# A change to a kernel

A Trainium2 kernel in raw Bass. Each change is traced through the code before it is run; then its result is given, and at the end why.

## The inputs

The reference program's inputs, by name, type and shape:

~~~text
dense_ctx: float32 [512, 16]
ids: int32 [512, 32]
tbl_0: float32 [1000, 16]
tbl_1: float32 [1250, 16]
tbl_2: float32 [1000, 16]
tbl_3: float32 [125000, 16]
tbl_4: float32 [1000, 16]
tbl_5: float32 [1000, 16]
tbl_6: float32 [125000, 16]
tbl_7: float32 [12500, 16]
tbl_8: float32 [1250, 16]
tbl_9: float32 [1000, 16]
tbl_10: float32 [12500, 16]
tbl_11: float32 [125000, 16]
tbl_12: float32 [1000, 16]
tbl_13: float32 [12500, 16]
tbl_14: float32 [12500, 16]
tbl_15: float32 [12500, 16]
tbl_16: float32 [12500, 16]
tbl_17: float32 [1250, 16]
tbl_18: float32 [1000, 16]
tbl_19: float32 [1250, 16]
tbl_20: float32 [1000, 16]
tbl_21: float32 [1250, 16]
tbl_22: float32 [125000, 16]
tbl_23: float32 [1000, 16]
tbl_24: float32 [1000, 16]
tbl_25: float32 [1000, 16]
tbl_26: float32 [1250, 16]
tbl_27: float32 [12500, 16]
tbl_28: float32 [12500, 16]
tbl_29: float32 [12500, 16]
tbl_30: float32 [1250, 16]
tbl_31: float32 [125000, 16]
W_top1: float32 [272, 512]
b_top1: float32 [512]
W_top2: float32 [512, 256]
b_top2: float32 [256]
W_top3: float32 [256, 1]
L0_rec_W0: float32 [128, 1024]
L0_rec_b0: float32 [128]
L0_rec_W1: float32 [128, 2048]
L0_rec_b1: float32 [128]
L0_rec_W2: float32 [128, 2048]
L0_rec_b2: float32 [128]
~~~

## The kernel

This version passes the check below. Lines that stand in the diff are not repeated here, as marked.

~~~python
# ... lines 1 to 4 stand in the diff
FIELDS, EMBED, BATCH = 32, 16, 512
HALF = 64
ROWS = 32
CHUNKS = BATCH // ROWS
N = ROWS * EMBED
GATHERS = FIELDS * ROWS // P
GROUP = 4
TILES = FIELDS * HALF // P
GROUPS = TILES // GROUP
# ... lines 14 to 21 stand in the diff
F32R = mybir.dt.float32r
I32 = mybir.dt.int32
U32 = mybir.dt.uint32
# ... lines 25 to 53 stand in the diff
    return tiles.rearrange("p t o -> p (t o)")
def dlrm_tower(nc, idx_in, row0_in, ident_in, signs_in, columns_in, table, dense, w_cin, w_top1, w_top2, out):
    with ExitStack() as ctx:
        def sb(name, shape, dt=F32):
            return ctx.enter_context(nc.sbuf_tensor(name, shape, dt))
        def psum(name):
            return ctx.enter_context(nc.psum_tensor(name, [P, N], F32))
        def sem(name):
            return ctx.enter_context(nc.semaphore(name))
        x_dram = nc.dram_tensor("x_scratch", (2, 2 * FIELDS, N), F32, kind="Internal").ap()
        idx = sb("idx", [P, CHUNKS * GATHERS], I32)
        row0 = sb("row0", [P, CHUNKS * GATHERS], I32)
        rows_all = sb("rows_all", [P, CHUNKS * GATHERS], I32)
        rows_now = sb("rows_now", [P, 2, GATHERS], I32)
        ident = sb("ident", [P, P])
        signs = sb("signs", [P, 2])
        gathered = sb("gathered", [P, 2, GATHERS, EMBED])
        x_t = sb("x_t", [P, P])
        x_pair = sb("x_pair", [P, 2, TILES, N])
        x_rep = sb("x_rep", [P, N])
        x_rot = sb("x_rot", [P, GROUP, N])
        x_half = sb("x_half", [P, N])
        z = sb("z", [P, Z_SLOTS, GROUP, N])
        z_high = sb("z_high", [P, PAIR_SLOTS, 2, N], F32R)
        z_low = sb("z_low", [P, PAIR_SLOTS, 2, N], F32R)
        zl_full = sb("zl_full", [P, N])
        zl_high = sb("zl_high", [P, N], F32R)
        zl_parts = sb("zl_parts", [P, N], F32R)
        w_sym = sb("w_sym", [P, GROUP + 1, FIELDS, GROUP])
        w_direct = sb("w_direct", [P, TILES, P])
        w_high = sb("w_high", [P, GROUP + TILES, P], F32R)
        w_low = sb("w_low", [P, GROUP + TILES, P], F32R)
        wl_high = sb("wl_high", [P, P], F32R)
        wl_parts = sb("wl_parts", [P, P], F32R)
        columns = sb("columns", [P, 11])
        bias, bt1, bt2, wt3 = columns[:, 0:3], columns[:, 3:7], columns[:, 7:9], columns[:, 9:11]
        kept01 = sb("kept01", [P, 2, N])
        kept2 = sb("kept2", [P, N])
        sum01 = sb("sum01", [P, BATCH])
        sum2 = sb("sum2", [P, BATCH])
        dense_rows = sb("dense_rows", [P, BATCH // P, EMBED])
        dense_t = sb("dense_t", [EMBED, BATCH])
        wt1 = sb("wt1", [P, 2, 512])
        wt1_dense = sb("wt1_dense", [EMBED, 512])
        wt2 = sb("wt2", [P, 4, 256])
        result = sb("result", [1, BATCH])
        hid1 = x_pair[:, 0, 0:4, :]
        hid2 = x_pair[:, 0, 4:6, :]
        w_raw = [x_pair[:, 1, 4 * i:4 * i + 4, :].rearrange("p t n -> p (t n)") for i in range(4)]
        w0_wide = w_raw[2].rearrange("p (f g) -> p f g", f=FIELDS)
        w0_tall = w_raw[3].rearrange("p (f g) -> p f g", g=FIELDS)
        acc0, acc1, acc2 = psum("acc0"), psum("acc1"), psum("acc2")
        h1 = psum("h1")
        h2 = [psum("h2_even"), psum("h2_odd")]
        x_bank = psum("x_bank")
        spare = psum("spare")
        w_bank = [spare, h2[1]]
        top_bank = [h1, h2[0], x_bank, spare]
        idx_here, w0_here, w1_here, w2_here = sem("idx_here"), sem("w0_here"), sem("w1_here"), sem("w2_here")
        ident_here, small_here, top_here = sem("ident_here"), sem("small_here"), sem("top_here")
        wide_made = sem("wide_made")
        rows_made, rows_copied = sem("rows_made"), sem("rows_copied")
        sym_made, w_turned, w_rounded, w_ready = sem("sym_made"), sem("w_turned"), sem("w_rounded"), sem("w_ready")
        w_copied = sem("w_copied")
        dense_here, dense_turned, dense_ready = sem("dense_here"), sem("dense_turned"), sem("dense_ready")
        gather_done = [sem("gather_even"), sem("gather_odd")]
        x_turned, x_copied, x_stored, x0_here = sem("x_turned"), sem("x_copied"), sem("x_stored"), sem("x0_here")
        xp_here = [[sem(f"xp_here_{b}_{k}") for k in range(GROUPS)] for b in range(2)]
# ... lines 122 to 128 stand in the diff
        top1_done, hid1_ready = sem("top1_done"), sem("hid1_ready")
        top2_done, hid2_ready, top3_done = sem("top2_done"), sem("hid2_ready"), sem("top3_done")
        result_ready, out_stored = sem("result_ready"), sem("out_stored")
        def at(first, per_iteration, turn):
            return first if turn is None else first + turn * (2 * per_iteration)
        def all_iterations(eng, iteration):
            for c in range(FIRST):
                iteration(c, None)
            with eng.Fori(0, TURNS) as turn:
                iteration(FIRST, turn)
                iteration(FIRST + 1, turn)
            for c in range(FIRST + 2 * TURNS, CHUNKS + 1):
                iteration(c, None)
        block = ctx.enter_context(nc.Block())
        @block.sync
        def _(sp):
            sp.dma_start(idx[:], idx_in).then_inc(idx_here, 16)
            sp.dma_start(row0[:], row0_in).then_inc(idx_here, 16)
            w0 = w_cin[0].rearrange("o (f g) -> o f g", g=FIELDS)
            for half in range(2):
                sp.dma_start(w0_tall[:, half * FIELDS:(half + 1) * FIELDS, :], w0).then_inc(w0_here, 16)
            sp.dma_start(w_raw[0], w_cin[1]).then_inc(w1_here, 16)
            sp.dma_start(w_raw[1], w_cin[2]).then_inc(w2_here, 16)
            def store_x(c, turn):
                sp.wait_ge(x_copied, at(c + 1, 1, turn))
                for half in range(2):
                    rows = x_dram[c % 2, half * FIELDS:(half + 1) * FIELDS, :]
                    sp.dma_start(rows.rearrange("(q j) (e b) -> (j e) q b", j=GATHERS, b=ROWS),
                                 x_t[:].rearrange("p (q b) -> p q b", b=ROWS)).then_inc(x_stored, 16)
            def load_x0(c, turn):
                sp.wait_ge(x_stored, at(32 * (c + 1), 32, turn))
                x = x_dram[c % 2]
                wide = [FIELDS, GROUP, N]
                sp.dma_start(x_rep[:], x[0:FIELDS].unsqueeze(1).to_broadcast(wide)).then_inc(x0_here, 16)
                for j in range(GROUP):
                    rotated = bass.AP(x.tensor, x.offset + GROUP * j * N, [[N, FIELDS], [N, GROUP], [1, N]])
                    sp.dma_start(x_rot[:, j, :], rotated).then_inc(x0_here, 16)
                sp.dma_start(x_half[:], x[ROT:ROT + FIELDS].unsqueeze(1).to_broadcast(wide)).then_inc(x0_here, 16)
            def load_pair(c, k):
                src = x_dram[c % 2, 2 * GROUP * k:2 * GROUP * (k + 1), :].rearrange("(t a) n -> a t n", a=2)
                for a in range(2):
                    sp.dma_start(x_pair[HALF * a:HALF * (a + 1), c % 2, GROUP * k:GROUP * (k + 1), :],
                                 src[a:a + 1].to_broadcast([HALF, GROUP, N])).then_inc(xp_here[c % 2][k], 16)
            store_x(0, None)
            load_x0(0, None)
            for k in range(GROUPS):
                load_pair(0, k)
            store_x(1, None)
            load_x0(1, None)
            sp.wait_ge(w_turned, W_LOTS)
# ... lines 179 to 185 stand in the diff
                    if k == 2 and c + 2 < CHUNKS:
                        load_x0(c + 2, turn)
                    if c and c + 1 < CHUNKS:
                        sp.wait_ge(z_made, at(used[k], STEPS, turn))
                        load_pair(c + 1, k)
            all_iterations(sp, iteration)
            sp.wait_ge(result_ready, 1)
            sp.dma_start(out.rearrange("b o -> o b"), result[:]).then_inc(out_stored, 16)
            sp.wait_ge(out_stored, 16)
        @block.gpsimd
        def _(pool):
            def copy_rows(c, turn):
                first = c * GATHERS if turn is None else turn * (2 * GATHERS) + c * GATHERS
                nc.gpsimd.tensor_copy(rows_now[:, c % 2, :],
                                      rows_all[:, bass.ds(first, GATHERS)]).then_inc(rows_copied, 1)
                pool.wait_ge(rows_copied, at(c + 1, 1, turn))
            def gather(c, j):
                pool.indirect_dma_start(
                    gathered[:, c % 2, j, :], None, table,
                    bass.IndirectOffsetOnAxis(ap=rows_now[:, c % 2, j:j + 1].bitcast(U32), axis=0),
                ).then_inc(gather_done[c % 2], 16)
            pool.wait_ge(rows_made, 1)
            for c in range(3):
                if c == 2:
                    pool.wait_ge(x_turned, 1)
                copy_rows(c, None)
# ... lines 212 to 225 stand in the diff
            all_iterations(pool, iteration)
        @block.vector
        def _(dve):
            dve.wait_ge(idx_here, 32)
            nc.vector.tensor_tensor(rows_all[:], idx[:], row0[:], ALU.add).then_inc(rows_made, 1)
            def diagonals(raw, first, dims):
                return bass.AP(raw.tensor, raw.offset + first, [list(raw.ap[0])] + dims)
            wide, tall = 2 * FIELDS, FIELDS
            nc.vector.memset(w_sym[:, GROUP], 0.0).then_inc(sym_made, 1)
            dve.wait_ge(wide_made, 2)
            nc.vector.tensor_tensor(
                w_sym[:, 0:GROUP],
                diagonals(w0_wide, 0, [[GROUP, GROUP], [wide + 1, FIELDS], [1, GROUP]]),
                diagonals(w0_tall, 0, [[GROUP * tall, GROUP], [tall + 1, FIELDS], [tall, GROUP]]),
                ALU.add).then_inc(sym_made, 1)
            dve.wait_ge(sym_made, 2)
            nc.vector.tensor_copy(w_sym[:, 0, :, 0], diagonals(w0_wide, 0, [[wide + 1, FIELDS]])).then_inc(sym_made, 1)
            nc.vector.tensor_tensor(
                w_sym[:, GROUP, 0:ROT, 0:3],
                diagonals(w0_wide, ROT, [[wide + 1, ROT], [0, 3]]),
                diagonals(w0_tall, ROT * tall, [[tall + 1, ROT], [0, 3]]),
                ALU.add).then_inc(sym_made, 1)
            dve.wait_ge(small_here, 16 * SMALL)
            for u in range(W_LOTS):
                dve.wait_ge(w_rounded, u + 1)
                if u == 1:
                    op = nc.vector.scalar_tensor_tensor(out=wl_parts[:], in0=wl_high[:].bitcast(F32),
                                                        scalar=signs[:, 1:2], in1=w_bank[1][:, 0:P],
                                                        op0=ALU.mult, op1=ALU.add)
                else:
                    first, n, column = split_weights(u)
                    op = nc.vector.tensor_tensor(flat(w_low[:, first:first + n]), w_bank[u % 2][:, column:],
                                                 flat(w_high[:, first:first + n]).bitcast(F32), ALU.subtract)
# ... lines 259 to 312 stand in the diff
            nc.vector.tensor_copy(result[:], acc2[0:1, :]).then_inc(result_ready, 1)
        @block.scalar
        def _(act):
            act.dma_start(ident[:], ident_in).then_inc(ident_here, 16)
            smalls = [(signs[:], signs_in), (columns[:], columns_in)]
            assert len(smalls) == SMALL
            for dst, src in smalls:
                act.dma_start(dst, src).then_inc(small_here, 16)
            act.dma_start(dense_rows[:], dense.rearrange("(t p) e -> p t e", p=P)).then_inc(dense_here, 16)
            act.wait_ge(w0_here, 32)
# ... lines 323 to 329 stand in the diff
                else:
                    first, n, column = split_weights(u)
                    if column:
                        nc.scalar.activation(flat(w_direct[:, 2 * (u - 2):2 * (u - 1)]), w_bank[u % 2][:, 0:column],
# ... lines 334 to 355 stand in the diff
            def layer_out(layer, chunk, pairs, turn):
                act.wait_ge(pairs_used, at(pairs, SPLITS, turn))
                if layer == 2:
                    relu(kept2[:], acc2, 2).then_inc(kept2_out, 1)
                    return
                acc, h, ready, out_sem = ((acc0, h1, h1_ready, kept0_out),
                                          (acc1, h2[chunk % 2], h2_ready, kept1_out))[layer]
                relu(h[0:HALF, :], acc, layer, 1)
# ... lines 364 to 392 stand in the diff
            assert len(tops) == TOPS
            for dst, src in tops:
                act.dma_start(dst, src).then_inc(top_here, 16)
            all_iterations(act, iteration)
            act.wait_ge(sum2_made, CHUNKS - 1)
            layer_out(2, CHUNKS - 1, SPLITS * CHUNKS, None)
            act.wait_ge(top_here, 16 * TOPS)
            for m in range(4):
                act.wait_ge(top1_done, m + 1)
                nc.scalar.activation(hid1[:, m, :], top_bank[m][:], ACT.Relu, bias=bt1[:, m:m + 1]).then_inc(hid1_ready, 1)
            for m in range(2):
                act.wait_ge(top2_done, m + 1)
                nc.scalar.activation(hid2[:, m, :], (acc0, acc1)[m][:], ACT.Relu, bias=bt2[:, m:m + 1]).then_inc(hid2_ready, 1)
        @block.tensor
        def _(pe):
            def turn_x(c, turn):
                pe.wait_ge(gather_done[c % 2], at(16 * GATHERS * (c // 2 + 1), 8 * GATHERS, turn))
                if c:
                    pe.wait_ge(x_copied, at(c, 1, turn))
                nc.tensor.transpose(x_bank[:, 0:P], gathered[:, c % 2].rearrange("p j e -> p (j e)"),
# ... lines 413 to 418 stand in the diff
                    pe.wait_ge(w1_here, 16)
                elif u == 6:
                    pe.wait_ge(w2_here, 16)
                if u >= 2:
                    pe.wait_ge(w_ready, u - 1)
                if u < 2:
                    flat_sym = w_sym[:].rearrange("o j f i -> o (j f i)")
                    tiles = [flat_sym[:, t * P:(t + 1) * P] for t in (range(GROUP) if u == 0 else [GROUP])]
                else:
                    layer, k = divmod(u - 2, GROUPS)
                    tiles = [w_raw[layer][:, t * P:(t + 1) * P] for t in range(GROUP * k, GROUP * (k + 1))]
# ... lines 430 to 475 stand in the diff
                        top1_first()
            def top1_first():
                pe.wait_ge(top_here, 16 * TOPS)
                pe.wait_ge(dense_ready, 1)
                pe.wait_ge(sum01_made, CHUNKS)
                pe.wait_ge(x_copied, CHUNKS)
                for m in range(4):
                    cols = slice(m * P, (m + 1) * P)
# ... lines 484 to 492 stand in the diff
                                 start=False, stop=True).then_inc(top1_done, 1)
            for k in range(4):
                pe.wait_ge(hid1_ready, k + 1)
                for m in range(2):
                    op = nc.tensor.matmul((acc0, acc1)[m][:], wt2[:, k, m * P:(m + 1) * P], hid1[:, k, :],
                                          start=k == 0, stop=k == 3)
                    if k == 3:
                        op.then_inc(top2_done, 1)
            for k in range(2):
                pe.wait_ge(hid2_ready, k + 1)
                op = nc.tensor.matmul(acc2[0:1, :], wt3[:, k:k + 1], hid2[:, k, :], start=k == 0, stop=k == 1)
            op.then_inc(top3_done, 1)
def kernel(**inputs):
    import concourse.bacc as bacc
    import numpy as np
    from concourse.bass_utils import run_bass_kernel_spmd
    tables = [np.asarray(inputs[f"tbl_{f}"]) for f in range(FIELDS)]
    first = np.concatenate([[0], np.cumsum([t.shape[0] for t in tables])[:-1]]).astype(np.int32)
    lay = lambda a: np.ascontiguousarray(
        a.reshape(CHUNKS, ROWS, P // ROWS, GATHERS).transpose(2, 1, 0, 3).reshape(P, CHUNKS * GATHERS))
    signs = np.zeros((P, 2), np.float32)
    signs[1::GROUP, 0] = -1.0
    signs[2::GROUP, 1] = -1.0
    arrays = {
        "idx": lay(np.asarray(inputs["ids"])),
        "row0": lay(np.broadcast_to(first, (BATCH, FIELDS))),
        "ident": np.eye(P, dtype=np.float32),
        "signs": signs,
        "table": np.concatenate(tables, axis=0),
        "dense_ctx": np.asarray(inputs["dense_ctx"]),
    }
    for i in range(3):
        arrays[f"W{i}"] = np.asarray(inputs[f"L0_rec_W{i}"])
    for name in ("W_top1", "W_top2"):
        arrays[name] = np.asarray(inputs[name])
    per_row = [inputs[name] for name in ("L0_rec_b0", "L0_rec_b1", "L0_rec_b2", "b_top1", "b_top2", "W_top3")]
    arrays["columns"] = np.concatenate([np.asarray(a).reshape(-1, P) for a in per_row], axis=0).T
    arrays = {f"in_{name}": np.ascontiguousarray(a) for name, a in arrays.items()}
    nc = bacc.Bacc("TRN2", target_bir_lowering=False, num_devices=1)
    ap = {name[3:]: nc.dram_tensor(name, a.shape, mybir.dt.from_np(a.dtype), kind="ExternalInput").ap()
          for name, a in arrays.items()}
    out = nc.dram_tensor("out", (BATCH, 1), F32, kind="ExternalOutput").ap()
    dlrm_tower(nc, ap["idx"], ap["row0"], ap["ident"], ap["signs"], ap["columns"], ap["table"], ap["dense_ctx"],
               [ap[f"W{i}"] for i in range(3)], ap["W_top1"], ap["W_top2"], out)
    return run_bass_kernel_spmd(nc, [arrays], core_ids=[0]).results[0]["out"]
~~~

## The check

Each version is built for the chip and then run in the instruction-level simulator with its race detector on. The run must end, and the outputs must be finite and agree with the reference within bounds. A version can fail by a data race, a semaphore race, a deadlock, NaN or inf, wrong values, a read of memory that it has not written, or a refusal by the build. The simulator fills memory that was never written with NaN and refuses most reads of bytes that still belong to an earlier tile.

## Change 1, to the kernel above

~~~diff
--- before.py
+++ after.py
@@ -1,4 +1,5 @@
 from contextlib import ExitStack
+from dataclasses import dataclass
 import concourse.bass as bass
 from concourse import mybir
 P = 128
@@ -14,8 +15,12 @@
 ROT = FIELDS // 2
 Z_SLOTS, PAIR_SLOTS = 3, 5
 W_LOTS = 2 + 2 * GROUPS
+X_LOT = 4
 X0_LOADS, SMALL, TOPS = GROUP + 2, 2, 3
-STEPS, SPLITS, POOLED = 2 * GROUPS + 1, 2 * GROUPS + 2, 2 * GROUPS
+DVE_SPLITS = {(2, 3)}
+STEPS, DIRECTS, SPLITS = 2 * GROUPS + 1, 2 * GROUPS, 2 * GROUPS + 2
+DVES = 2 + len(DVE_SPLITS)
+POOLS = SPLITS - DVES
 FIRST = 2
 TURNS = (CHUNKS - 4 - FIRST + 1) // 2
 F32 = mybir.dt.float32
@@ -25,29 +30,38 @@
 ALU = mybir.AluOpType
 ACT = mybir.ActivationFunctionType
 AX = mybir.AxisListType
-assert N == 512 and TILES == 16 and GROUPS == 4 and STEPS % Z_SLOTS == 0 and SPLITS % PAIR_SLOTS == 0
-def steps(c):
-    layers = [1] * (c < CHUNKS) + [0] * (c + 1 < CHUNKS) + [2] * (c >= 1)
-    if c == 0:
-        g, s, p = 1, 2, 0
-    elif c < CHUNKS:
-        g, s, p = STEPS * c - 3, SPLITS * c - 2, POOLED * c - 4
-    else:
-        g, s, p = STEPS * c - 4, SPLITS * c - 4, POOLED * c - 4
-    out = []
-    for layer in layers:
-        for k in range(1 if layer == 0 else GROUPS):
-            out.append((layer, k, g, s, p))
-            g, s, p = g + 1, s + (2 if layer == 0 else 1), p + (layer != 0)
-    return out
-def pairs_through(g):
-    last = STEPS * (CHUNKS - 1) - 3
-    if g < 3:
-        return 2 + g
-    if g < last:
-        c, k = divmod(g + 3, STEPS)
-        return SPLITS * c - 2 + k + 1 + (k >= GROUPS)
-    return SPLITS * (CHUNKS - 1) - 2 + g - last + 1
+assert N == 512 and TILES == 16 and GROUPS == 4 and STEPS % Z_SLOTS == 0 and 2 * SPLITS % PAIR_SLOTS == 0
+@dataclass
+class Step:
+    layer: int
+    chunk: int
+    k: int
+    group: int
+    split: int
+    direct: int
+    pool: int
+    dve: int
+    @property
+    def by_pool(self):
+        return self.layer != 0 and (self.layer, self.k) not in DVE_SPLITS
+    @property
+    def splits(self):
+        return 2 if self.layer == 0 else 1
+def plan():
+    counts, iterations = [1, 2, 0, 0, 2], []
+    for c in range(CHUNKS + 1):
+        layers = [(1, c)] * (c < CHUNKS) + [(0, c + 1)] * (c + 1 < CHUNKS) + [(2, c - 1)] * (c >= 1)
+        iterations.append([])
+        for layer, chunk in layers:
+            for k in range(1 if layer == 0 else GROUPS):
+                step = Step(layer, chunk, k, *counts)
+                iterations[-1].append(step)
+                more = (1, step.splits, layer != 0, step.by_pool, 0 if step.by_pool else step.splits)
+                counts = [a + b for a, b in zip(counts, more)]
+    return iterations
+START = Step(0, 0, 0, 0, 0, 0, 0, 0)
+PLAN = plan()
+BY_GROUP = {step.group: step for steps in PLAN for step in steps} | {0: START}
 def split_weights(u):
     return (0, GROUP, 0) if u == 0 else (GROUP + 2 * (u - 2), 2, 2 * P)
 def flat(tiles):
@@ -122,7 +136,7 @@
         z_made, last_made = sem("z_made"), sem("last_made")
         high_made, last_high = sem("high_made"), sem("last_high")
         low_dve, low_pool, last_parts = sem("low_dve"), sem("low_pool"), sem("last_parts")
-        pairs_used = sem("pairs_used")
+        pairs_used, direct_used = sem("pairs_used"), sem("direct_used")
         h1_ready, h2_ready = sem("h1_ready"), sem("h2_ready")
         kept0_out, kept1_out, kept2_out = sem("kept0_out"), sem("kept1_out"), sem("kept2_out")
         sum01_made, sum2_made = sem("sum01_made"), sem("sum2_made")
@@ -179,7 +193,7 @@
             for k in range(GROUPS):
                 load_pair(1, k)
             def iteration(c, turn):
-                used = {k: g + 1 for layer, k, g, _, _ in steps(c) if layer == 2}
+                used = {step.k: step.group + 1 for step in PLAN[c] if step.layer == 2}
                 if c + 2 < CHUNKS:
                     store_x(c + 2, turn)
                 for k in range(GROUPS):
@@ -212,14 +226,15 @@
                 for j in range(GATHERS):
                     gather(c, j)
             def iteration(c, turn):
-                split = [(g, s) for layer, _, g, s, _ in steps(c) if layer]
+                split = [step for step in PLAN[c] if step.by_pool]
                 if c + 3 < CHUNKS:
                     pool.wait_ge(x_turned, at(c + 2, 1, turn))
                     copy_rows(c + 3, turn)
-                for n, (g, s) in enumerate(split):
-                    pool.wait_ge(high_made, at(s + 1, SPLITS, turn))
-                    nc.gpsimd.tensor_tensor(z_low[:, s % PAIR_SLOTS], z[:, g % Z_SLOTS, 2:4],
-                                            z_high[:, s % PAIR_SLOTS].bitcast(F32), ALU.subtract).then_inc(low_pool, 1)
+                for n, step in enumerate(split):
+                    pool.wait_ge(high_made, at(step.split + 1, SPLITS, turn))
+                    slot = step.split % PAIR_SLOTS
+                    nc.gpsimd.tensor_tensor(z_low[:, slot], z[:, step.group % Z_SLOTS, 2:4],
+                                            z_high[:, slot].bitcast(F32), ALU.subtract).then_inc(low_pool, 1)
                     if c + 3 < CHUNKS:
                         for j in range(n * GATHERS // len(split), (n + 1) * GATHERS // len(split)):
                             gather(c + 3, j)
@@ -259,54 +274,63 @@
                 op.then_inc(w_ready, 1)
             dve.wait_ge(dense_turned, 1)
             nc.vector.tensor_copy(dense_t[:], w_bank[0][0:EMBED, :]).then_inc(dense_ready, 1)
-            def layer0_products(chunk, g, turn):
-                dve.wait_ge(x0_here, at(X0_LOADS * 16 * (chunk + 1), X0_LOADS * 16, turn))
-                nc.vector.tensor_tensor(z[:, g % Z_SLOTS], x_rep[:].unsqueeze(1).to_broadcast([P, GROUP, N]),
+            def free_slot(step, turn):
+                if step.group < Z_SLOTS:
+                    return
+                last = BY_GROUP[step.group - Z_SLOTS]
+                if last.layer:
+                    dve.wait_ge(direct_used, at(last.direct + 1, DIRECTS, turn))
+                if last.by_pool:
+                    dve.wait_ge(low_pool, at(last.pool + 1, POOLS, turn))
+            def products0(step, turn):
+                dve.wait_ge(x0_here, at(X0_LOADS * 16 * (step.chunk + 1), X0_LOADS * 16, turn))
+                nc.vector.tensor_tensor(z[:, step.group % Z_SLOTS], x_rep[:].unsqueeze(1).to_broadcast([P, GROUP, N]),
                                         x_rot[:], ALU.mult).then_inc(z_made, 1)
                 nc.vector.tensor_tensor(zl_full[:], x_rep[:], x_half[:], ALU.mult).then_inc(last_made, 1)
-            def layer0_low(chunk, g, s, turn):
-                for pair in range(2):
-                    dve.wait_ge(high_made, at(s + pair + 1, SPLITS, turn))
-                    nc.vector.tensor_tensor(z_low[:, (s + pair) % PAIR_SLOTS], z[:, g % Z_SLOTS, 2 * pair:2 * pair + 2],
-                                            z_high[:, (s + pair) % PAIR_SLOTS].bitcast(F32),
-                                            ALU.subtract).then_inc(low_dve, 1)
-                dve.wait_ge(last_high, at(chunk + 1, 1, turn))
-                nc.vector.scalar_tensor_tensor(out=zl_parts[:], in0=zl_high[:].bitcast(F32), scalar=signs[:, 0:1],
-                                               in1=zl_full[:], op0=ALU.mult, op1=ALU.add).then_inc(last_parts, 1)
-            def hidden_products(layer, chunk, k, g, turn):
-                if layer == 1:
+            def products(step, turn):
+                chunk, k = step.chunk, step.k
+                if step.layer == 1:
                     dve.wait_ge(xp_here[chunk % 2][k], at(32 * (chunk // 2 + 1), 16, turn))
                 if k == 0:
-                    dve.wait_ge(h1_ready if layer == 1 else h2_ready, at(chunk + 1, 1, turn))
-                h = h1 if layer == 1 else h2[chunk % 2]
-                nc.vector.tensor_tensor(z[:, g % Z_SLOTS], h[:].unsqueeze(1).to_broadcast([P, GROUP, N]),
+                    dve.wait_ge(h1_ready if step.layer == 1 else h2_ready, at(chunk + 1, 1, turn))
+                h = h1 if step.layer == 1 else h2[chunk % 2]
+                nc.vector.tensor_tensor(z[:, step.group % Z_SLOTS], h[:].unsqueeze(1).to_broadcast([P, GROUP, N]),
                                         x_pair[:, chunk % 2, GROUP * k:GROUP * (k + 1), :],
                                         ALU.mult).then_inc(z_made, 1)
+            def low_parts(step, turn):
+                for i in range(step.splits):
+                    s = step.split + i
+                    tiles = slice(2 * i, 2 * i + 2) if step.layer == 0 else slice(2, 4)
+                    dve.wait_ge(high_made, at(s + 1, SPLITS, turn))
+                    nc.vector.tensor_tensor(z_low[:, s % PAIR_SLOTS], z[:, step.group % Z_SLOTS, tiles],
+                                            z_high[:, s % PAIR_SLOTS].bitcast(F32), ALU.subtract).then_inc(low_dve, 1)
+                if step.layer == 0:
+                    dve.wait_ge(last_high, at(step.chunk + 1, 1, turn))
+                    nc.vector.scalar_tensor_tensor(out=zl_parts[:], in0=zl_high[:].bitcast(F32),
+                                                   scalar=signs[:, 0:1], in1=zl_full[:],
+                                                   op0=ALU.mult, op1=ALU.add).then_inc(last_parts, 1)
             def sum_components(chunk, turn, kept, total, ready, made):
                 dve.wait_ge(ready, at(chunk + 1, 1, turn))
                 first = chunk * ROWS if turn is None else turn * (2 * ROWS) + chunk * ROWS
                 nc.vector.tensor_reduce(total[:, bass.ds(first, ROWS)], kept.rearrange("p (e b) -> p b e", b=ROWS),
                                         AX.X, ALU.add).then_inc(made, 1)
             def iteration(c, turn):
-                todo = steps(c)
                 behind = None
-                for n, (layer, k, g, s, _) in enumerate(todo):
-                    if g >= Z_SLOTS:
-                        dve.wait_ge(pairs_used, at(pairs_through(g - Z_SLOTS), SPLITS, turn))
-                    if layer == 0:
-                        layer0_products(c + 1, g, turn)
-                        behind = g, s
-                    else:
-                        hidden_products(layer, c + 1 - layer, k, g, turn)
-                    if behind and (layer or n + 1 == len(todo)):
-                        layer0_low(c + 1, *behind, turn)
-                        behind = None
+                last = len(PLAN[c]) - 1
+                for n, step in enumerate(PLAN[c]):
+                    free_slot(step, turn)
+                    (products if step.layer else products0)(step, turn)
+                    if behind:
+                        low_parts(behind, turn)
+                    behind = None if step.by_pool else step
+                    if n == last and behind:
+                        low_parts(behind, turn)
                     if n == 1 and c >= 1:
                         sum_components(c - 1, turn, kept01[:, (c - 1) % 2], sum01, kept1_out, sum01_made)
-                    if n == min(GROUPS, len(todo) - 1) and c >= 2:
+                    if n == min(5, last) and c >= 2:
                         sum_components(c - 2, turn, kept2[:], sum2, kept2_out, sum2_made)
-            layer0_products(0, 0, None)
-            layer0_low(0, 0, 0, None)
+            products0(START, None)
+            low_parts(START, None)
             all_iterations(dve, iteration)
             sum_components(CHUNKS - 1, None, kept2[:], sum2, kept2_out, sum2_made)
             dve.wait_ge(top3_done, 1)
@@ -323,7 +347,14 @@
             for half in range(2):
                 nc.scalar.activation(w0_wide[:, :, half * FIELDS:(half + 1) * FIELDS], w0_tall[:, 0:FIELDS, :],
                                      ACT.Copy).then_inc(wide_made, 1)
+            def copy_x(c, turn):
+                act.wait_ge(x_turned, at(c + 1, 1, turn))
+                if c:
+                    act.wait_ge(x_stored, at(32 * c, 32, turn))
+                nc.scalar.activation(x_t[:], x_bank[:, 0:P], ACT.Copy).then_inc(x_copied, 1)
             for u in range(W_LOTS):
+                if u == X_LOT:
+                    copy_x(0, None)
                 act.wait_ge(w_turned, u + 1)
                 if u == 1:
                     op = nc.scalar.activation(wl_high[:], w_bank[1][:, 0:P], ACT.Copy)
@@ -334,22 +365,18 @@
                                              ACT.Copy).then_inc(w_copied, 1)
                     op = nc.scalar.activation(flat(w_high[:, first:first + n]), w_bank[u % 2][:, column:], ACT.Copy)
                 op.then_inc(w_rounded, 1)
-            def copy_x(c, turn):
-                act.wait_ge(x_turned, at(c + 1, 1, turn))
-                if c:
-                    act.wait_ge(x_stored, at(32 * c, 32, turn))
-                nc.scalar.activation(x_t[:], x_bank[:, 0:P], ACT.Copy).then_inc(x_copied, 1)
-            def round_pair(g, s, first, turn):
-                act.wait_ge(z_made, at(g + 1, STEPS, turn))
-                if s >= PAIR_SLOTS:
-                    act.wait_ge(pairs_used, at(s - PAIR_SLOTS + 1, SPLITS, turn))
-                nc.scalar.activation(z_high[:, s % PAIR_SLOTS], z[:, g % Z_SLOTS, first:first + 2],
-                                     ACT.Copy).then_inc(high_made, 1)
-            def round_layer0(chunk, g, s, turn):
-                round_pair(g, s, 0, turn)
-                round_pair(g, s + 1, 2, turn)
-                act.wait_ge(last_made, at(chunk + 1, 1, turn))
-                nc.scalar.activation(zl_high[:], zl_full[:], ACT.Copy).then_inc(last_high, 1)
+            def high_parts(step, turn):
+                act.wait_ge(z_made, at(step.group + 1, STEPS, turn))
+                for i in range(step.splits):
+                    s = step.split + i
+                    tiles = slice(2 * i, 2 * i + 2) if step.layer == 0 else slice(2, 4)
+                    if s >= PAIR_SLOTS:
+                        act.wait_ge(pairs_used, at(s - PAIR_SLOTS + 1, SPLITS, turn))
+                    nc.scalar.activation(z_high[:, s % PAIR_SLOTS], z[:, step.group % Z_SLOTS, tiles],
+                                         ACT.Copy).then_inc(high_made, 1)
+                if step.layer == 0:
+                    act.wait_ge(last_made, at(step.chunk + 1, 1, turn))
+                    nc.scalar.activation(zl_high[:], zl_full[:], ACT.Copy).then_inc(last_high, 1)
             def relu(dst, acc, layer, half=None):
                 rows = slice(None) if half is None else slice(HALF * half, HALF * (half + 1))
                 return nc.scalar.activation(dst, acc[rows, :], ACT.Relu, bias=bias[rows, layer:layer + 1])
@@ -364,29 +391,24 @@
                 relu(h[HALF:P, :], acc, layer, 1).then_inc(ready, 1)
                 relu(kept01[HALF * layer:HALF * (layer + 1), chunk % 2], acc, layer, 0).then_inc(out_sem, 1)
             def iteration(c, turn):
-                todo = steps(c)
-                ends = {layer: s + (2 if layer == 0 else 1) for layer, _, _, s, _ in todo}
-                for n, (layer, _, g, s, _) in enumerate(todo):
-                    if n == 2 and c >= 2:
-                        layer_out(2, c - 2, todo[0][3], turn)
-                    if n == 6:
+                ends = {step.layer: step.split + step.splits for step in PLAN[c]}
+                for n, step in enumerate(PLAN[c]):
+                    if n == 3 and c >= 2:
+                        layer_out(2, c - 2, PLAN[c][0].split, turn)
+                    if n == 7:
                         layer_out(1, c, ends[1], turn)
                         if c + 2 < CHUNKS:
                             copy_x(c + 2, turn)
-                    if n == 7 and 0 in ends:
+                    if n == 8:
                         layer_out(0, c + 1, ends[0], turn)
-                    if layer == 0:
-                        round_layer0(c + 1, g, s, turn)
-                    else:
-                        round_pair(g, s, 2, turn)
+                    high_parts(step, turn)
                 if c == 0:
                     layer_out(1, 0, ends[1], None)
                     copy_x(2, None)
                     layer_out(0, 1, ends[0], None)
-            copy_x(0, None)
             act.wait_ge(small_here, 16 * SMALL)
-            round_layer0(0, 0, 0, None)
-            layer_out(0, 0, 2, None)
+            high_parts(START, None)
+            layer_out(0, 0, START.splits, None)
             copy_x(1, None)
             tops = [(wt1[:], w_top1[0:2 * P, :].rearrange("(k p) n -> p k n", p=P)), (wt1_dense[:], w_top1[2 * P:, :]),
                     (wt2[:], w_top2.rearrange("(k p) n -> p k n", p=P))]
@@ -413,6 +435,8 @@
                                     ident[:]).then_inc(x_turned, 1)
             pe.wait_ge(ident_here, 16)
             for u in range(W_LOTS):
+                if u == X_LOT:
+                    turn_x(0, None)
                 if u == 0:
                     pe.wait_ge(sym_made, 4)
                 elif u == 2:
@@ -430,46 +454,49 @@
                 for i, tile in enumerate(tiles):
                     op = nc.tensor.transpose(w_bank[u % 2][:, i * P:(i + 1) * P], tile, ident[:])
                 op.then_inc(w_turned, 1)
-            turn_x(0, None)
             pe.wait_ge(dense_here, 16)
             pe.wait_ge(w_ready, W_LOTS - 1)
             for i in range(BATCH // P):
                 op = nc.tensor.transpose(w_bank[0][0:EMBED, i * P:(i + 1) * P], dense_rows[:, i, :], ident[:])
             op.then_inc(dense_turned, 1)
-            def direct_pair(acc, w, zs, start=False):
+            acc = [acc0, acc1, acc2]
+            def direct_pair(step, turn):
+                if step.k == 0 and step.chunk:
+                    pe.wait_ge(kept1_out if step.layer == 1 else kept2_out, at(step.chunk, 1, turn))
+                pe.wait_ge(z_made, at(step.group + 1, STEPS, turn))
+                lot = GROUPS * (step.layer - 1) + step.k
                 for i in range(2):
-                    nc.tensor.matmul(acc[:], w[:, i], zs[:, i], start=start and i == 0, stop=False)
-            def split_pair(acc, w_tile, s, start=False, stop=False):
-                slot = s % PAIR_SLOTS
-                for part, (w, zs) in enumerate(((w_high, z_high), (w_low, z_high), (w_high, z_low))):
-                    for i in range(2):
-                        op = nc.tensor.matmul(acc[:], w[:, w_tile + i], zs[:, slot, i],
-                                              start=start and part == i == 0, stop=stop and part == 2 and i == 1)
-                op.then_inc(pairs_used, 1)
-            def layer0(chunk, s, turn):
-                if chunk:
-                    pe.wait_ge(kept0_out, at(chunk, 1, turn))
-                for pair in range(2):
-                    pe.wait_ge(low_dve, at(2 * chunk + pair + 1, 2, turn))
-                    if pair == 1:
-                        pe.wait_ge(last_parts, at(chunk + 1, 1, turn))
+                    op = nc.tensor.matmul(acc[step.layer][:], w_direct[:, 2 * lot + i], z[:, step.group % Z_SLOTS, i],
+                                          start=step.k == i == 0, stop=False)
+                op.then_inc(direct_used, 1)
+            def split_pairs(step, turn):
+                if step.layer == 0 and step.chunk:
+                    pe.wait_ge(kept0_out, at(step.chunk, 1, turn))
+                for pair in range(step.splits):
+                    if step.by_pool:
+                        pe.wait_ge(low_pool, at(step.pool + 1, POOLS, turn))
+                    else:
+                        pe.wait_ge(low_dve, at(step.dve + pair + 1, DVES, turn))
+                    if step.layer == 0 and pair == 1:
+                        pe.wait_ge(last_parts, at(step.chunk + 1, 1, turn))
                         nc.tensor.matmul(acc0[:], wl_parts[:], zl_parts[:], start=False, stop=False)
-                    split_pair(acc0, 2 * pair, s + pair, start=pair == 0, stop=pair == 1)
-            def hidden(layer, chunk, k, g, s, p, turn):
-                acc = acc1 if layer == 1 else acc2
-                if k == 0 and chunk:
-                    pe.wait_ge(kept1_out if layer == 1 else kept2_out, at(chunk, 1, turn))
-                lot = GROUPS * (layer - 1) + k
-                pe.wait_ge(z_made, at(g + 1, STEPS, turn))
-                direct_pair(acc, w_direct[:, 2 * lot:2 * lot + 2], z[:, g % Z_SLOTS, 0:2], start=k == 0)
-                pe.wait_ge(low_pool, at(p + 1, POOLED, turn))
-                split_pair(acc, GROUP + 2 * lot, s, stop=k + 1 == GROUPS)
+                    slot = (step.split + pair) % PAIR_SLOTS
+                    tile = 2 * pair if step.layer == 0 else GROUP + 2 * (GROUPS * (step.layer - 1) + step.k)
+                    first = step.layer == pair == 0
+                    last = pair == 1 or step.k + 1 == GROUPS
+                    for part, (w, zs) in enumerate(((w_high, z_high), (w_low, z_high), (w_high, z_low))):
+                        for i in range(2):
+                            op = nc.tensor.matmul(acc[step.layer][:], w[:, tile + i], zs[:, slot, i],
+                                                  start=first and part == i == 0, stop=last and part == 2 and i == 1)
+                    op.then_inc(pairs_used, 1)
             def iteration(c, turn):
-                for n, (layer, k, g, s, p) in enumerate(steps(c)):
-                    if layer == 0:
-                        layer0(c + 1, s, turn)
-                    else:
-                        hidden(layer, c + 1 - layer, k, g, s, p, turn)
+                behind = PLAN[c - 1][-1] if c else None
+                for n, step in enumerate(PLAN[c]):
+                    if step.layer:
+                        direct_pair(step, turn)
+                    if behind:
+                        split_pairs(behind, turn)
+                    behind = step
                     if n == 3 and c + 2 < CHUNKS:
                         turn_x(c + 2, turn)
                     if n == 2 and c == CHUNKS:
@@ -484,9 +511,10 @@
                     nc.tensor.matmul(top_bank[m][:], wt1_dense[:, cols], dense_t[:], start=True, stop=False)
                     nc.tensor.matmul(top_bank[m][:], wt1[:, 0, cols], sum01[:], start=False, stop=False)
             pe.wait_ge(w_ready, W_LOTS)
-            layer0(0, 0, None)
+            split_pairs(START, None)
             turn_x(1, None)
             all_iterations(pe, iteration)
+            split_pairs(PLAN[CHUNKS][-1], None)
             pe.wait_ge(sum2_made, CHUNKS)
             for m in range(4):
                 nc.tensor.matmul(top_bank[m][:], wt1[:, 1, m * P:(m + 1) * P], sum2[:],
~~~

### Trace

1. Hunks in order.
- Import `dataclass`.
- Constants: `X_LOT = 4`, `DVE_SPLITS`, `DIRECTS`, `DVES`, `POOLS`.
- `steps`/`pairs_through` become `Step`, `plan`, `START`, `PLAN`, `BY_GROUP`.
- New semaphore `direct_used`.
- SP: `used` from `PLAN`.
- Pool: loops over `by_pool` steps, `low_pool` counted by `POOLS`.
- DVE: `free_slot`, `products0`, `products`, `low_parts`; z slots guarded by `direct_used` and `low_pool` instead of `pairs_used`.
- ACT: `copy_x(0)` moved into the weight loop; `high_parts`; `layer_out` at n == 3, 7, 8.
- PE: `turn_x(0)` moved to lot 4; `direct_pair` and `split_pairs` separated, with the split one step behind; last split after the iterations.

2. Constants and the plan. STEPS = 9, DIRECTS = 8, SPLITS = 10, DVES = 3, POOLS = 7, CHUNKS = 16, TURNS = 11 // 2 = 5. Counts start at group 1, split 2, direct 0, pool 0, dve 2.
- c = 0: layer 1 chunk 0 takes groups 1 to 4 and splits 2 to 5, with direct 0 to 3 and pool 0 to 3. Layer 0 chunk 1 takes group 5, splits 6 and 7, dve 2. There is no layer 2, so `PLAN[0][-1]` is the layer 0 step.
- c = 1: groups 6 to 9, splits 8 to 11; layer 0 chunk 2 is group 10, splits 12 and 13, dve 4; layer 2 chunk 0 is groups 11 to 14, splits 14 to 17, pool 8, 9, 10, and k = 3 on dve 6.
- c = 2 starts at group 15, split 18, direct 12, pool 11, dve 7. The growth per iteration is 9, 10, 8, 7, 3, matching the constants that `at` doubles per turn. Two iterations move z by 18 (0 mod 3) and pairs by 20 (0 mod 5), so the slots repeat in the loop. `Step` has eight fields and receives 3 + 5.

3. Does the weight loop with `X_LOT` stall? PE at u = 4 runs `turn_x(0)`, which waits only on `gather_done` for c = 0 (`if c:` skips `x_copied`). ACT at u = 4 runs `copy_x(0)`, waiting `x_turned` >= 1, after consuming lots 0 to 3. The gathers of chunks 0 and 1 depend on `rows_made` and `rows_copied` alone, because Pool waits on `x_turned` only for c = 2. Nothing there depends on lot 4, so this place moves on. SP reaches `sp.wait_ge(w_turned, W_LOTS)` after `store_x(1, None)` and `load_x0(1, None)`, which need `x_copied` 2. That comes from `copy_x(1)` after START, whose pair data were loaded earlier, so it is reached too.

4. START. DVE makes group 0 (`z_made` 1) and ACT rounds splits 0 and 1. DVE makes both low parts (`low_dve` 2) and `last_parts` 1. PE `split_pairs(START, None)` stands before `all_iterations`, giving `pairs_used` 2. ACT `layer_out(0, 0, START.splits, None)` waits for 2 and raises `h1_ready` to 1. DVE group 1 waits `h1_ready` >= 1 and is met.

5. Iteration 0 on PE, with `behind = None` at first. n = 0: `direct_pair` group 1, no split. n = 1: direct 2, split of group 1 (`pairs_used` 3). n = 2: direct 3, split 2 (4). n = 3: direct 4, split 3 (5), then `turn_x(2)`. n = 4 is group 5, layer 0: no direct, split 4 (6). The iteration ends with `behind` = group 5 unsplit, so `pairs_used` stands at 6.
The slots in this iteration: group 3 reuses slot 0 after START with no waits in `free_slot`, but `h1_ready` 1 came after PE had consumed `low_dve` 2, which orders it. Group 4 waits `direct_used` 1 and `low_pool` 1; group 5 waits 2 and 2, both reached. ACT's `pairs_used` waits for splits 5, 6 and 7 are 1, 2 and 3, also reached.
DVE finishes group 5: `z_made` 6, and `low_parts` at n == last, `low_dve` 4.

6. Iteration 0 on ACT. Its five steps never reach n = 7 or 8, so the tail runs. `layer_out(1, 0, ends[1], None)` waits `pairs_used` >= 5 + 1 = 6, met at PE's n = 4. `copy_x(2, None)` waits `x_turned` 3, met by `turn_x(2)`. Then `layer_out(0, 1, ends[0], None)` has `ends[0]` = 6 + 2 = 8, so it waits `pairs_used` >= 8 where 6 has been reached. The missing two are the splits of group 5.

7. Who can give those two? PE iteration 1 begins with `behind = PLAN[c - 1][-1]` = group 5. For n = 0, step = group 6, layer 1, and the order in the code is
`if step.layer: direct_pair(step, turn)` and then `if behind: split_pairs(behind, turn)`.
So PE first meets `pe.wait_ge(z_made, at(step.group + 1, STEPS, turn))`, which is `z_made` >= 7, in its own program order. `z_made` is 6: one from START and five from groups 1 to 5. (The `kept1_out` >= 1 wait before it is met by `layer_out(1, 0, ...)`.)

8. Can DVE make group 6? In iteration 1, `products` with layer 1, chunk 1, k = 0 waits `h1_ready` at(2, 1, None) = 2 ahead of the multiply that carries `.then_inc(z_made, 1)`. `h1_ready` is 1. Its second increment comes only from `layer_out(0, 1, ...)`, the ACT call held in step 6. Each `layer_out` of layer 0 or 1 gives `ready` a single increment, on `relu(h[HALF:P, :], acc, layer, 1).then_inc(ready, 1)`.
The cycle is closed: PE waits `z_made` 7 from DVE; DVE waits `h1_ready` 2 from ACT; ACT waits `pairs_used` 8 from PE's split of group 5, which stands behind PE's wait. Nothing else increments these three semaphores in the printed lines, and the data dependence itself (group 6 needs h1 of chunk 1) forbids the order.

9. Would the later iterations have it too? From c = 1 on, layer 0 is followed by layer 2 steps in the same iteration, so its split runs behind the first layer 2 direct product, whose h2 depends on layer 1 instead. Only the boundary from iteration 0 to 1 has layer 0 as the last step.

10. Remaining places. `zl_parts` and `zl_full` rewrites at group 10 are preceded by `direct_used` of group 7, issued after the split of group 5; the Trainium skill page on TensorE says matmuls complete in program order, so that is ordered. `z_low` slots follow ACT's `pairs_used` wait through `high_made`. The new low part on DVE for (2, 3) is a legal SBUF subtract, like the layer 0 one. No race is seen before iteration 1.

11. Weighing. The cycle of steps 6 to 8 holds on every schedule and stops PE, DVE and ACT at the start of iteration 1, with values 6, 1 and 6 in `z_made`, `h1_ready` and `pairs_used`. No earlier race or refusal was found. The forecast is a deadlock.

Verdict before the run: it deadlocks (chance of passing: 3 in 100).

### Result

The version deadlocked.

~~~text
DeadlockException: Deadlock detected!
simulate(): machine quiescent with 18 timeline(s) still parked — deadlock:
  Core 0: ACT waits for PE, PE waits for DVE, DVE waits for ACT.
  The program has branches, so an instruction said to be still to come may never run.
  Core 0: ACT is stuck at I-1245 (Activation, kernel.py:382): pairs_used (Sem139) is 6 and must be >= 8. PE I-1803 (Matmult, kernel.py:489) would add 1, but comes 8 instructions after I-1794, where PE is stuck; 73 more instructions would add to it.
  Core 0: PE is stuck at I-1794 (Matmult, kernel.py:469): z_made (Sem132) is 6 and must be >= 7. DVE I-725 (TensorTensor, kernel.py:297) would add 1, but DVE is stuck at it; 65 more instructions would add to it.
~~~

## Trying a fix

Steps 6 to 8 found it: `pairs_used` 6 of 8, `z_made` 6 of 7. Step 9 misses `c == CHUNKS`: there `direct_pair` awaits `kept2_out` 15 before the split that `layer_out(2, 14, ...)` needs. At both boundaries the held split must precede `direct_pair`.

~~~diff
--- before.py
+++ after.py
@@ -492,4 +492,7 @@
             def iteration(c, turn):
                 behind = PLAN[c - 1][-1] if c else None
+                if c in (1, CHUNKS):
+                    split_pairs(behind, turn)
+                    behind = None
                 for n, step in enumerate(PLAN[c]):
                     if step.layer:
~~~

At c = 1 group 5's splits raise `pairs_used` to 8 before PE waits for `z_made` 7. At c = 16 the last split of chunk 14 lets ACT raise `kept2_out` to 15. Both iterations are unrolled, each split still runs once, and the total stays 160. The main risk is a race in slot reuse that the deadlock hid: group 13 reuses a layer 0 slot with no wait in `free_slot`, though `low_parts` has waited for `high_made`. Chance of passing: 84 in 100.

The patched version failed with a data race.

~~~text
RaceCondition: Single-core race (core 0)
WRITE(z) without proper synchronization with prior op READ(z) which is DVE instruction #40, but this WRITE is only synchronized with DVE instructions through #37.
Prior Instruction I-750 : DVE TensorTensor wait:S[high_made]>=14 out=[dt.float32r@z_low_set+3072:[[5120, 128], [1, 1024]]] in=[dt.float32@z_set+3072:[[6144, 128], [1, 1024]], dt.float32@z_high_set+3072:[[5120, 128], [1, 1024]]] op=AluOpType.subtract  update:S[low_dve]++1
Current Instruction I-756 : DVE TensorTensor out=[dt.float32@z_set+2048:[[6144, 128], [1, 2048]]] in=[dt.float32@h2_even_set:[[512, 128], [0, 4], [1, 512]], dt.float32@x_pair_set+4096:[[16384, 128], [1, 2048]]] op=AluOpType.mult  update:S[z_made]++1
~~~

### A second try, on top of the first

The deadlock is gone, and a second fault that it hid now shows. DVE's write of `z` at offset 2048, slot 1, is group 13, which is 13 mod 3. The prior read is `low_parts` of group 10, the one with `high_made` 14. `free_slot(13)` finds `last` = group 10, with layer 0 and `by_pool` false, so it waits for nothing. The earlier wait for `high_made` covers ACT's reads only; program order on DVE does not prove that its own read has ended. The change set this off by replacing the `pairs_used` guard. A repair must count that read: group 10 has `dve` 4 and two splits, so `low_dve` must reach 6. Group 17 after group 14 has the same gap, with count 7. An `else` in `free_slot` serves both.

~~~diff
--- before.py
+++ after.py
@@ -283,4 +283,6 @@
                 if last.by_pool:
                     dve.wait_ge(low_pool, at(last.pool + 1, POOLS, turn))
+                else:
+                    dve.wait_ge(low_dve, at(last.dve + last.splits, DVES, turn))
             def products0(step, turn):
                 dve.wait_ge(x0_here, at(X0_LOADS * 16 * (step.chunk + 1), X0_LOADS * 16, turn))
~~~

Every slot last read by DVE is now rewritten only after `low_dve` counts that read. The awaited `low_parts` always stands earlier in DVE's own order, at most one step after its products, so the wait cannot close a cycle. The count grows by `DVES` = 3 per iteration, which `at` doubles per turn. `zl_full` is ordered through `last_parts` and `direct_used`. A further hidden race, perhaps around the kept sums, remains the risk. Chance of passing: 86 in 100.

The patched version passed the check.

The run confirms the final pair of patches; the first failed alone, the second was not run without the first, and the patched version was not run on a chip. They cure both faults. No needed overlap is lost: at both boundaries the next direct product needs the held split first. For groups 3 and 8 the `low_dve` wait repeats an order that `h1_ready` gives. "`low_dve` must reach 6" is too narrow: the old `pairs_used` guard would also order that read.

## Why change 1 failed

The deciding rule for the deadlock comes from the code: an engine cannot pass a wait whose increment depends on its own later instructions. In the original kernel PE ran `layer0` and `hidden` in full at their own step, so nothing was carried over. A chip would hang as well, because the cycle lies in the program's own semaphore waits; no chip run is shown.

The rule for the race comes from the second run: the detector does not take DVE's program order as proof that an earlier DVE read has ended before a later DVE write to the same bytes. Before the change, `dve.wait_ge(pairs_used, at(pairs_through(g - Z_SLOTS), SPLITS, turn))` covered this: PE raises `pairs_used` only after it has waited for the low parts, so the wait came back to DVE with its own read counted.

The trace in hindsight. The forecast was right, by the true cause. Steps 6 to 8 decided it; their 6, 8, 7 and `h1_ready` 2 recount correctly, and the message confirms the first three.

Step 9 answers its question wrongly by stopping at "Only the boundary from iteration 0 to 1". The boundary from 15 to 16 also deadlocks by the code, though no run left that place alone unmended. `layer_out(2, 14, ...)` waits for `pairs_used` >= 156, yet the carried split leaves it at 155. That is why the patched version names `CHUNKS`.

Step 3 misnames what START reads: its products take `x_rep`, `x_rot` and `x_half`, which `load_x0(0, None)` loads, and no pair data. These too are loaded earlier, so its conclusion stands.

Step 11 is loose in placing ACT at the start of iteration 1: as step 6 says, ACT is held in the tail of iteration 0, in `layer_out(0, 1, ends[0], None)`.

Step 10 checks `zl_parts`, `zl_full` and the `z_low` slots, but not the reuse of a `z` slot that DVE itself read last. The race lay there, in iteration 1, beyond the point where step 10 stops. Step 5 had asked that question for group 3 alone, where `h1_ready` gives the order.

To carry over. When a change defers an engine's work by one step, check at every step, the first and last iteration boundaries included, whether the wait now placed ahead of the deferred work needs that work's increment through other engines. When it also replaces a guard on a slot, check that each read the old guard covered is still ordered before the rewrite, by the new guard or by another wait, the writing engine's own reads included.
